# A change to a kernel

A Trainium2 kernel in raw Bass. Each change is traced through the code before it is run; then its result is given, and at the end why.

## The inputs

The reference program's inputs, by name, type and shape:

~~~text
x: float32 [1250, 768]
src: int32 [20000]
dst: int32 [20000]
L0_gnn_W: float32 [768, 768]
L0_gnn_b: float32 [768]
L0_mix_w_qkv: float32 [768, 2304]
L0_mix_w_proj: float32 [768, 768]
L0_mix_b_proj: float32 [768]
L0_ffn_router_w: float32 [8, 768]
L0_ffn_router_b: float32 [8]
L0_ffn_expert_w: float32 [8, 768, 768]
L0_ffn_expert_b: float32 [8, 768]
L1_gnn_W1: float32 [768, 2048]
L1_gnn_att_src1: float32 [4, 512]
L1_gnn_att_dst1: float32 [4, 512]
L1_gnn_b1: float32 [2048]
L1_gnn_W2: float32 [2048, 768]
L1_gnn_att_src2: float32 [1, 768]
L1_gnn_att_dst2: float32 [1, 768]
L1_gnn_b2: float32 [768]
L1_mix_W_qkv: float32 [768, 2304]
L1_mix_b_qkv: float32 [2304]
L1_mix_W_proj: float32 [768, 768]
L1_mix_b_proj: float32 [768]
L1_ffn_gate_w: float32 [16, 768]
L1_ffn_w1: float32 [16, 256, 768]
L1_ffn_w2: float32 [16, 768, 256]
L1_ffn_w3: float32 [16, 256, 768]
L1_ffn_sw1: float32 [512, 768]
L1_ffn_sw2: float32 [768, 512]
L1_ffn_sw3: float32 [512, 768]
~~~

## The kernel

This version passes the check below. Parts that the changes do not touch are left out, as marked.

~~~python
import concourse.bass as bass
from concourse import mybir
from contextlib import ExitStack
F32 = mybir.dt.float32
F16 = mybir.dt.float16
F32R = mybir.dt.float32r
BF16 = mybir.dt.bfloat16
I32 = mybir.dt.int32
I16 = mybir.dt.int16
U32 = mybir.dt.uint32
ACT = mybir.ActivationFunctionType
ALU = mybir.AluOpType
AX_X = mybir.AxisListType.X
P = 128
T = 1250
NT = 125
TILES = T // NT
CW = 418
CH = 3
TP = CW * CH
D = 768
FC = D // P
HALF = D // 2
EC = 160
EPS = 1e-5
NG0 = (2 * T // P + 8 + 1) // 2 * 2
NG1 = (2 * T // P + 16 + 1) // 2 * 2
SLOTS = NG1 * P
BIG = -1.0e30
class Chain:
    def __init__(self, eng, sem, start=0):
        self.eng, self.sem, self.n = eng, sem, start
# ... lines 33 to 40 left out
class Kit:
    def __init__(self, nc, ctx):
        self.nc, self.ctx, self.sems, self.sem_ctx = nc, ctx, [], ctx
    def sb(self, name, shape, dt=F32, ctx=None):
        return (ctx or self.ctx).enter_context(self.nc.sbuf_tensor(name, shape, dt))
    def sem(self, name):
        handle = self.sem_ctx.enter_context(self.nc.semaphore(name))
        self.sems.append(handle)
        return handle
    def soft_sem(self, name):
        return self.ctx.enter_context(self.nc.semaphore(name))
    def take_sems(self):
        taken, self.sems = self.sems, []
        return taken
def cols(c):
    return slice(c * CW, (c + 1) * CW)
def tile_cols(t):
    return slice(t * NT, (t + 1) * NT)
# ... lines 59 to 63 left out
    k.ident = k.sb("ident", [P, P])
    k.ones = k.sb("ones", [P, P])
    k.avg = k.sb("avg", [P, P])
# ... lines 67 to 69 left out
    with nc.Block(no_gpsimd_drain=True) as block:
        @block.gpsimd
        def _(pool):
            nc.gpsimd.memset(k.ident[:], 0.0).then_inc(zeroed, 1)
            pool.wait_ge(zeroed, 1)
            nc.gpsimd.affine_select(out=k.ident[:], in_=k.ident[:], compare_op=ALU.not_equal, fill=1.0, base=0,
                                    pattern=[[-1, P]], channel_multiplier=1).then_inc(zeroed, 1)
            pool.wait_ge(zeroed, 2)
            nc.gpsimd.iota(k.index16[:], [[1, 16]], base=0, channel_multiplier=0,
                           allow_small_or_imprecise_dtypes=True).then_inc(zeroed, 1)
        @block.vector
        def _(dve):
            nc.vector.memset(k.heads2[:], 0.0).then_inc(made, 1)
            nc.vector.memset(k.ones[:], 1.0).then_inc(made, 1)
            nc.vector.memset(k.avg[:], 1.0 / D).then_inc(made, 1)
            dve.wait_ge(made, 1)
            nc.vector.memset(k.heads2[0:64, 0:64], 1.0).then_inc(made, 1)
            nc.vector.memset(k.heads2[64:128, 64:128], 1.0).then_inc(made, 1)
def norm_nodes_stage(k, x_dram):
    nc, ps = k.nc, k.ps
    loaded = [k.sem(f"x_loaded{g}") for g in range(2)]
    order, stats, rooted, normed = k.sem("ln0_order"), k.sem("ln0_var"), k.sem("ln0_std"), k.sem("ln0_normed")
    turned, copied = k.sem("ln0_turned"), k.sem("ln0_copied")
# ... lines 93 to 96 left out
        with nc.Block(no_gpsimd_drain=True) as block:
            @block.sync
            def _(sp):
                for g in range(2):
                    two_parts(sp, k.x_node[:, 5 * g:5 * g + 5, :],
                              x_dram[625 * g:625 * g + 625, :].rearrange("(t p) d -> p t d", p=NT), loaded[g])
# ... lines 103 to 121 left out
            def _(pe):
                for c in range(FC):
                    if c >= 2:
                        pe.wait_ge(copied, c - 1)
                    for t in range(TILES):
                        if c == 0:
                            pe.wait_ge(normed, t + 1)
                        mm = nc.tensor.transpose(ps[:, 3 * (c % 2) + t // 4, NT * (t % 4):NT * (t % 4) + NT],
                                                 k.x_node[:, t, P * c:P * c + P], k.ident[0:NT, 0:NT])
                    mm.then_inc(turned, 1)
            @block.scalar
            def _(act):
                act.wait_ge(stats, 1)
                nc.scalar.activation(rstd[:], rstd[:], ACT.Sqrt).then_inc(rooted, 1)
                for c in range(FC):
                    g = 3 * (c % 2)
                    act.wait_ge(turned, c + 1)
                    nc.scalar.activation(k.nT[:, c, 0:8 * NT].rearrange("p (b n) -> p b n", b=2), ps[:, g:g + 2, 0:4 * NT], ACT.Copy)
                    nc.scalar.activation(k.nT[:, c, 8 * NT:T], ps[:, g + 2, 0:2 * NT], ACT.Copy).then_inc(copied, 1)
def linear_attention_stage(k, w_kv, w_q, rows_dram):
    nc, ps = k.nc, k.ps
# ... lines 143 to 152 left out
    with ExitStack() as ctx:
# ... lines 154 to 174 left out
        rec = flat[:, 3 * TP:3 * TP + 2 * CW].rearrange("p (s n) -> p s n", s=2)
# ... lines 176 to 179 left out
        def weight(i):
# ... lines 181 to 183 left out
        with nc.Block(no_gpsimd_drain=True) as block:
            @block.sync
            def _(sp):
                for i in range(KV + FC):
                    if i >= 1:
                        sp.wait_ge(s["w_split"], i)
                    src = w_kv[i] if i < KV else w_q[i - KV]
                    sp.dma_start(weight(i)[0].rearrange("p (f n) -> p f n", f=FC), src).then_inc(s["w_in"], 16)
# ... lines 192 to 340 left out
def counts_stage(k, src_dram, dst_dram, dst_groups_dram):
    nc, ps = k.nc, k.ps
# ... lines 343 to 349 left out
    turned, placed, far_out = k.sem("counts_turned"), k.sem("counts_placed"), [k.sem(f"far_stored{h}") for h in range(2)]
# ... lines 351 to 367 left out
        with nc.Block(no_gpsimd_drain=True) as block:
            @block.sync
            def _(sp):
                sp.dma_start(gi[:], dst_groups_dram).then_inc(g_in, 16)
                sp.dma_start(ei[:, 0, :], src_dram).then_inc(e_in, 16)
                sp.dma_start(ei[:, 1, :], dst_dram).then_inc(e_in, 16)
                for t in range(TILES):
                    sp.wait_ge(summed, 2 * t + 2)
                    two_parts(sp, k.far_dram[t], far[:, t % 2, 0:T], far_out[t % 2])
                for h in range(2):
                    sp.wait_ge(far_out[h], 32 * (TILES // 2))
            @block.gpsimd
            def _(pool):
                nc.gpsimd.memset(zero[:], 0.0).then_inc(row, 1)
                nc.gpsimd.iota(idx[:], [[1, TP]], base=0, channel_multiplier=0,
                               allow_small_or_imprecise_dtypes=True).then_inc(row, 1)
                pool.wait_ge(row, 2)
                nc.gpsimd.iota(gx[:], [[1, NG]], base=0, channel_multiplier=0,
                               allow_small_or_imprecise_dtypes=True).then_inc(row, 1)
# ... lines 387 to 506 left out
    nc, ps = k.nc, k.ps
# ... lines 508 to 524 left out
        with nc.Block(no_gpsimd_drain=True) as block:
            @block.scalar
            def _(act):
                nc.scalar.activation(k.dinv[:], k.dinv[:], ACT.Sqrt).then_inc(rooted, 1)
                act.wait_ge(rowd, 1)
                nc.scalar.activation(dinvb[:, 0:1000].rearrange("p (b n) -> p b n", b=2), ps[:, 6:8, 0:500], ACT.Copy)
                nc.scalar.activation(dinvb[:, 1000:T], ps[:, 5, 0:250], ACT.Copy).then_inc(rows_out, 1)
                for t in range(TILES):
                    nc.scalar.activation(whole[:, :, t, :], k.counts[:, t, :].rearrange("p (c n) -> p c n", c=CH), ACT.Copy).then_inc(cast, 1)
# ... lines 534 to 617 left out
def project_stage(k, name, ins, parted, w_dram, loads, prepare, vector_out, scalar_out=None, lows=None):
    nc, ps = k.nc, k.ps
# ... lines 620 to 624 left out
    with ExitStack() as ctx:
# ... lines 626 to 632 left out
        with nc.Block(no_gpsimd_drain=True) as block:
            @block.sync
            def _(sp):
                for o in range(FC):
                    if o >= 2:
                        sp.wait_ge(w_split, o - 1)
                        if parted < nk:
                            sp.wait_ge(done, o - 1)
                    sp.dma_start(w[:, o % 2], w_dram[o]).then_inc(wl[o % 2], 16)
                    if o == 1:
                        loads(sp)
# ... lines 644 to 678 left out
            def _(dve):
                def weights_low(o):
                    dve.wait_ge(w_high, o + 1)
                    nc.vector.tensor_tensor(wlo[:, o % 2], w[:, o % 2], whi[:, o % 2].bitcast(F32), ALU.subtract).then_inc(w_split, 1)
                for n in range(parted):
                    dve.wait_ge(high, n + 1)
                    nc.vector.tensor_tensor(low[n], chunks[n], hi[:, n, :].bitcast(F32), ALU.subtract).then_inc(split, 1)
# ... lines 686 to 692 left out
def mix_project_stage(k, w_dram, bias_dram, x_dram):
    nc = k.nc
    x_in, b_in, badd = k.sem("x1_x"), k.sem("x1_bias"), k.sem("x1_bias_sum")
    with ExitStack() as ctx:
        bias = k.sb("x1_bias", [P, 2, FC], ctx=ctx)
        def loads(sp):
            for j in range(2):
                sp.dma_start(bias[:, j, :], bias_dram[j]).then_inc(b_in, 16)
            sp.dma_start(k.xT[:, :, 0:T], x_dram).then_inc(x_in, 16)
        def prepare(dve):
            nc.vector.memset(k.xT[:, :, T:TP], 0.0).then_inc(badd, 1)
# ... lines 704 to 713 left out
def norm_stage(k, name, finished=()):
    nc, ps = k.nc, k.ps
    mean, cen, sq, var, eps, root, rec = (k.sem(f"{name}_{x}") for x in
                                          ("mean", "centred", "squared", "var", "eps", "root", "inverse"))
    with ExitStack() as ctx:
        s = k.sb(f"{name}_sq", [P, 2, FC, CW], ctx=ctx)
        r = k.sb(f"{name}_r", [P, CH, CW], ctx=ctx)
        with nc.Block(no_gpsimd_drain=True) as block:
            @block.tensor
            def _(pe):
                def means(c):
                    for f in range(FC):
                        mm = nc.tensor.matmul(ps[:, c, 0:CW], k.avg[:], k.xT[:, f, cols(c)], start=(f == 0), stop=(f == FC - 1))
                    mm.then_inc(mean, 1)
                def variances(c):
                    for f in range(FC):
                        pe.wait_ge(sq, FC * c + f + 1)
                        mm = nc.tensor.matmul(ps[:, 3 + c, 0:CW], k.avg[:], s[:, c % 2, f, :], start=(f == 0), stop=(f == FC - 1))
                    mm.then_inc(var, 1)
# ... lines 733 to 739 left out
            def _(pool):
                for handle in finished:
                    pool.sem_clear(handle)
            @block.vector
            def _(dve):
                def centre(c, fs):
                    if 0 in fs:
                        dve.wait_ge(mean, c + 1)
                    for f in fs:
                        nc.vector.tensor_tensor(k.nT[:, f, cols(c)], k.xT[:, f, cols(c)], ps[:, c, 0:CW], ALU.subtract).then_inc(cen, 1)
                def spread(c):
                    dve.wait_ge(var, c + 1)
                    nc.vector.tensor_scalar(r[:, c, :], ps[:, 3 + c, 0:CW], EPS, None, ALU.add).then_inc(eps, 1)
                def scale(c):
                    dve.wait_ge(root, c + 1)
                    nc.vector.reciprocal(r[:, c, :], r[:, c, :]).then_inc(rec, 1)
                    dve.wait_ge(rec, c + 1)
                    for f in range(FC):
                        nc.vector.tensor_tensor(k.nT[:, f, cols(c)], k.nT[:, f, cols(c)], r[:, c, :], ALU.mult)
# ... lines 759 to 768 left out
            def _(act):
                def squares(c):
                    for f in range(FC):
                        act.wait_ge(cen, FC * c + f + 1)
                        if c >= 2:
                            act.wait_ge(var, c - 1)
                        nc.scalar.activation(s[:, c % 2, f, :], k.nT[:, f, cols(c)], ACT.Square).then_inc(sq, 1)
                def roots(c):
                    act.wait_ge(eps, c + 1)
                    nc.scalar.activation(r[:, c, :], r[:, c, :], ACT.Sqrt).then_inc(root, 1)
# ... lines 779 to 784 left out
def routed_front_stage(k, E, NG, rw_dram, rb_dram, eb_dram, rows_dram):
    nc, ps = k.nc, k.ps
    SCORES, COUNTS, TURN, COMB = 6, 7, 3, 0
    RT = 3
    FIRST, HALFWAY = 3, 7
    mean, cen, sq, var, eps, root, rec, scaled = (k.sem(f"ln1_{x}") for x in (
# ... lines 791 to 793 left out
    turned, copied, sent = k.sem("s0_turned"), k.sem("s0_copied"), k.soft_sem("s0_sent")
    bias_done, out = k.sem("rb_done"), k.sem("rb_out")
    with ExitStack() as ctx:
# ... lines 797 to 812 left out
        before = k.sb("r0_before", [NT, NT], ctx=ctx)
# ... lines 814 to 825 left out
        with nc.Block() as block:
            @block.sync
            def _(sp):
                sp.dma_start(rw[:], rw_dram).then_inc(w_in, 16)
                sp.dma_start(rb[:], rb_dram.partition_broadcast(NT)).then_inc(w_in, 16)
                sp.dma_start(eb[:], eb_dram).then_inc(w_in, 16)
            @block.tensor
            def _(pe):
                def means(c):
                    for f in range(FC):
                        mm = nc.tensor.matmul(ps[:, c, 0:CW], k.avg[:], k.xT[:, f, cols(c)], start=(f == 0), stop=(f == FC - 1))
                    mm.then_inc(mean, 1)
                def variances(c):
                    for f in range(FC):
                        pe.wait_ge(sq, FC * c + f + 1)
                        mm = nc.tensor.matmul(ps[:, 3 + c, 0:CW], k.avg[:], s[:, c % 2, f, :], start=(f == 0), stop=(f == FC - 1))
                    mm.then_inc(var, 1)
# ... lines 843 to 848 left out
                def turn(t):
                    for h in range(2):
                        n = 2 * t + h
                        if n >= RT:
                            pe.wait_ge(copied, n - RT + 1)
                        for f in range(3):
                            mm = nc.tensor.transpose(ps[0:NT, TURN + n % RT, P * f:P * f + P], k.nT[:, 3 * h + f, tile_cols(t)],
                                                     k.ident[:])
                        mm.then_inc(turned, 1)
# ... lines 858 to 871 left out
                both = hot[:, 2].rearrange("p t e -> p (t e)")
# ... lines 873 to 892 left out
            def _(act):
                def squares(c):
                    for f in range(FC):
                        act.wait_ge(cen, FC * c + f + 1)
                        if c >= 2:
                            act.wait_ge(var, c - 1)
                        nc.scalar.activation(s[:, c % 2, f, :], k.nT[:, f, cols(c)], ACT.Square).then_inc(sq, 1)
                def roots(c):
                    act.wait_ge(eps, c + 1)
                    nc.scalar.activation(r[:, c, :], r[:, c, :], ACT.Sqrt).then_inc(root, 1)
                def copy(t):
                    for n in (2 * t, 2 * t + 1):
                        act.wait_ge(turned, n + 1)
                        nc.scalar.activation(node[:, t, HALF * (n % 2):HALF * (n % 2) + HALF], ps[0:NT, TURN + n % RT, 0:HALF],
                                             ACT.Copy).then_inc(copied, 1)
                squares(0)
                squares(1)
                roots(0)
                squares(2)
                roots(1)
                roots(2)
# ... lines 914 to 927 left out
            def _(pool):
# ... lines 929 to 939 left out
                for t in range(TILES):
                    pool.wait_ge(copied, 2 * t + 2)
                    for j in range(2):
                        pool.indirect_dma_start(rows_dram, bass.IndirectOffsetOnAxis(ap=k.slot[:, j, t:t + 1], axis=0),
# ... lines 944 to 946 left out
            def _(dve):
                ch = Chain(dve, order)
                def centre(c, fs):
                    if 0 in fs:
                        dve.wait_ge(mean, c + 1)
                    for f in fs:
                        nc.vector.tensor_tensor(k.nT[:, f, cols(c)], k.xT[:, f, cols(c)], ps[:, c, 0:CW], ALU.subtract).then_inc(cen, 1)
                def spread(c):
                    dve.wait_ge(var, c + 1)
                    nc.vector.tensor_scalar(r[:, c, :], ps[:, 3 + c, 0:CW], EPS, None, ALU.add).then_inc(eps, 1)
                def scale(c):
                    dve.wait_ge(root, c + 1)
                    nc.vector.reciprocal(r[:, c, :], r[:, c, :]).then_inc(rec, 1)
                    dve.wait_ge(rec, c + 1)
                    for f in range(FC):
                        nc.vector.tensor_tensor(k.nT[:, f, cols(c)], k.nT[:, f, cols(c)], r[:, c, :], ALU.mult).then_inc(scaled, 1)
                centre(0, range(FC))
                centre(1, range(FC))
                spread(0)
                centre(2, range(FC))
                scale(0)
                spread(1)
                spread(2)
                scale(1)
                scale(2)
# ... lines 972 to 981 left out
                for t in range(TILES):
                    ch.step(nc.vector.max_index(idx[:, t, :], top[:, t, :], sc[:, t, :]))
                    ch.step(nc.vector.tensor_scalar(ex_sb[:, t, :], sc[:, t, :], top[:, t, 0:1], None, ALU.subtract))
                ch.wait()
                nc.vector.tensor_tensor(tmp[:, 0, :], top[:, :, 1], top[:, :, 0], ALU.subtract).then_inc(neg, 1)
# ... lines 987 to 994 left out
                ch.then(nc.vector.reciprocal(tmp[:, 3, :], tmp[:, 2, :]))
# ... lines 996 to 999 left out
                ch.then(nc.vector.reciprocal(tmp[:, 5, :], tmp[:, 4, :]))
# ... lines 1001 to 1003 left out
                ch.step(nc.vector.tensor_copy(k.weight[:], pr[:]))
# ... lines 1005 to 1035 left out
                nc.vector.tensor_copy(k.slot[:], row[:]).then_inc(slots, 1)
                for o in range(FC):
                    dve.wait_ge(bias_done, o + 1)
                    g = 3 * (o % 2)
                    xo = k.xT[:, o, :].rearrange("p (c n) -> p c n", c=CH)
                    nc.vector.tensor_tensor(xo, xo, ps[:, g:g + CH, 0:CW], ALU.add).then_inc(out, 1)
def combine_stage(k, name, rows_dram, out_dram=None):
    nc, ps = k.nc, k.ps
    got = [k.soft_sem(f"{name}_got{h}") for h in range(4)]
    mixed, both, turned, added = (k.sem(f"{name}_{x}") for x in ("mixed", "both", "turned", "added"))
    with ExitStack() as ctx:
# ... lines 1047 to 1049 left out
        with nc.Block() as block:
            @block.sync
            def _(sp):
                if out_dram is not None:
                    for a, b in ((0, 4), (4, 8), (8, TILES)):
                        sp.wait_ge(added, 2 * b)
                        sp.dma_start(out_dram[:, :, NT * a:NT * b], k.xT[:, :, NT * a:NT * b]).then_inc(stored, 16)
                    sp.wait_ge(stored, 48)
            @block.gpsimd
            def _(pool):
                for t in range(TILES):
                    if t >= 4:
                        pool.wait_ge(turned, 2 * (t - 3))
                    for j in range(2):
                        pool.indirect_dma_start(y[:, t % 4, j, :], None, rows_dram,
                                                bass.IndirectOffsetOnAxis(ap=k.slot[:, j, t:t + 1], axis=0)).then_inc(got[t % 4], 16)
            @block.vector
            def _(dve):
                def add(t):
                    for h in range(2):
                        n = 2 * t + h
                        dve.wait_ge(turned, n + 1)
                        nc.vector.tensor_tensor(k.xT[:, 3 * h:3 * h + 3, tile_cols(t)], k.xT[:, 3 * h:3 * h + 3, tile_cols(t)],
                                                ps[:, n % 8, 0:3 * NT].rearrange("p (f n) -> p f n", f=3), ALU.add).then_inc(added, 1)
                for t in range(TILES):
                    dve.wait_ge(got[t % 4], 32 * (t // 4 + 1))
                    nc.vector.tensor_scalar(y[:, t % 4, 0, :], y[:, t % 4, 0, :], k.weight[:, t, 0:1], None, ALU.mult).then_inc(mixed, 1)
                    dve.wait_ge(mixed, t + 1)
                    nc.vector.scalar_tensor_tensor(out=y[:, t % 4, 0, :], in0=y[:, t % 4, 1, :], scalar=k.weight[:, t, 1:2],
                                                   in1=y[:, t % 4, 0, :], op0=ALU.mult, op1=ALU.add).then_inc(both, 1)
                    if t >= 1:
                        add(t - 1)
                add(TILES - 1)
            @block.tensor
            def _(pe):
                for t in range(TILES):
                    pe.wait_ge(both, t + 1)
                    for h in range(2):
                        n = 2 * t + h
                        if n >= 8:
                            pe.wait_ge(added, n - 7)
                        for f in range(3):
# ... lines 1092 to 1097 stand in the diff
    return mm
class Single:
    def __init__(self, i, m, end=False):
        self.i, self.m = i, m
        self.j, self.x = 2 * i + m, m
        self.first = isinstance(i, int) and i == 0 and m == 0
        self.end, self.last = end, end and m == 1
    def next(self):
        return Single(self.i, 1) if self.m == 0 else Single(self.i + 1, 0)
    def before(self):
        return Single(self.i, 0) if self.m == 1 else Single(self.i - 1, 1)
    def second(self):
        return Single(self.i + 1, self.m)
def block_stage(k, name, NG, E, w_dram, rows_dram):
    nc, ps = k.nc, k.ps
    WC = FC * D
    WA = WC // 2
    s = {n: k.sem(f"{name}_{n}") for n in (
        "x_turned", "x_high", "x_split", "a_high", "a_split", "v_high", "v_split", "y_done", "y_out")}
    xl, al, vl, st = ([k.sem(f"{name}_{n}{h}") for h in range(2)] for n in ("x_in", "a_in", "v_in", "stored"))
    PART = {"a": (slice(0, WA), al), "v": (slice(WA, WC), vl)}
    with ExitStack() as ctx:
# ... lines 1120 to 1139 left out
        with nc.Block(no_gpsimd_drain=True) as block:
            @block.sync
            def _(sp):
                def x_in(b):
                    ge(sp, s["x_turned"], b.j - 1)
                    sp.dma_start(x[:, b.x, :], rows_dram[bass.ds(b.j * P, P), :]).then_inc(xl[b.x], 16)
                def part_in(b, n):
                    part, landed = PART[n]
                    e = sp.value_load(k.group_expert[0:1, bass.ds(b.j, 1)], min_val=0, max_val=E - 1)
                    ge(sp, s[n + "_split"], b.j - 1)
                    sp.dma_start(w[:, b.x, part], w_dram[bass.ds(e, 1), :, part].rearrange("e p n -> (e p) n")).then_inc(landed[b.x], 16)
# ... lines 1151 to 1161 left out
            def _(pe):
                def turn_x(b):
                    pe.wait_ge(xl[b.x], 16 * (b.i + 1))
                    ge(pe, s["x_split"], b.j)
                    for f in range(FC):
                        mm = nc.tensor.transpose(ps[:, f // 3, P * (f % 3):P * (f % 3) + P], x[:, b.x, P * f:P * f + P], k.ident[:])
                    mm.then_inc(s["x_turned"], 1)
                def product(b):
                    pe.wait_ge(s["x_split"], b.j + 1)
                    ge(pe, s["y_out"], b.j - 1)
                    for f in range(FC):
# ... lines 1173 to 1176 left out
                        for q in range(2):
                            c0 = D * f + HALF * q
                            mm = three_passes(nc, ps[:, 2 + 2 * b.x + q, 0:HALF], (xhi[:, b.x, f, :], xlo[:, b.x, f, :]),
                                              (whi[:, b.x, c0:c0 + HALF], wlo[:, b.x, c0:c0 + HALF]), f == 0, f == FC - 1)
# ... lines 1181 to 1188 left out
            def _(act):
# ... lines 1190 to 1199 left out
                def y_out(b):
# ... lines 1201 to 1206 left out
                    act.dma_start(rows_dram[bass.ds(b.j * P, P), :], y[:, b.x, :]).then_inc(st[b.x], 16)
# ... lines 1208 to 1221 left out
            def _(dve):
                def low(b, n):
                    part = PART[n][0]
                    dve.wait_ge(s[n + "_high"], b.j + 1)
                    nc.vector.tensor_tensor(wlo[:, b.x, part], w[:, b.x, part], whi[:, b.x, part].bitcast(F32), ALU.subtract)\
                        .then_inc(s[n + "_split"], 1)
                def x_low(b):
                    dve.wait_ge(s["x_high"], b.j + 1)
                    nc.vector.tensor_tensor(xlo[:, b.x, :, :].rearrange("p (b f) n -> p b (f n)", b=2), ps[:, 0:2, 0:3 * P],
                                            xhi[:, b.x, :, :].rearrange("p (b f) n -> p b (f n)", b=2).bitcast(F32),
                                            ALU.subtract).then_inc(s["x_split"], 1)
# ... lines 1233 to 1241 left out
def gated_block_stage(k, name, NG, E, w_dram, rows_dram):
    nc, ps = k.nc, k.ps
# ... lines 1244 to 1252 left out
    with ExitStack() as ctx:
# ... lines 1254 to 1277 left out
        with nc.Block(no_gpsimd_drain=True) as block:
            @block.sync
            def _(sp):
                def x_in(b):
                    ge(sp, s["x_turned"], b.j - 1)
                    sp.dma_start(x[:, b.x, :], rows_dram[bass.ds(b.j * P, P), :]).then_inc(xl[b.x], 16)
                def part_in(b, n):
                    part, landed = PART[n]
                    e = sp.value_load(k.group_expert[0:1, bass.ds(b.j, 1)], min_val=0, max_val=E - 1)
                    ge(sp, s[n + "_split"], b.j - 1)
                    sp.dma_start(w[:, b.x, part], w_dram[bass.ds(e, 1), :, part].rearrange("e p n -> (e p) n")).then_inc(landed[b.x], 16)
# ... lines 1289 to 1303 left out
            def _(pe):
# ... lines 1305 to 1328 left out
                def result(b):
# ... lines 1330 to 1332 left out
                    for f in range(KH):
                        for q in range(2):
                            c0 = W1 + D * f + HALF * q
# ... lines 1336 to 1351 left out
            def _(act):
# ... lines 1353 to 1366 left out
                def y_out(b):
# ... lines 1368 to 1372 left out
                    act.dma_start(rows_dram[bass.ds(b.j * P, P), :], y[:, b.x, :]).then_inc(st[b.x], 16)
# ... lines 1374 to 1398 left out
            def _(dve):
# ... lines 1400 to 1404 left out
                def x_low(b):
                    dve.wait_ge(s["x_high"], b.j + 1)
                    nc.vector.tensor_tensor(xlo[:, b.x, :, :].rearrange("p (b f) n -> p b (f n)", b=2), ps[:, 0:2, 0:3 * P],
                                            xhi[:, b.x, :, :].rearrange("p (b f) n -> p b (f n)", b=2).bitcast(F32),
                                            ALU.subtract).then_inc(s["x_split"], 1)
                def hidden_low(b):
                    dve.wait_ge(s["h_high"], b.j + 1)
                    nc.vector.tensor_tensor(hlo[:].rearrange("p f n -> p (f n)"), ps[:, 4, 0:256],
                                            hhi[:].rearrange("p f n -> p (f n)").bitcast(F32), ALU.subtract).then_inc(s["h_split"], 1)
# ... lines 1414 to 1433 left out
def flow_attention_stage(k, w_qk, b_qk, w_v, b_v, x_keep):
    nc, ps = k.nc, k.ps
# ... lines 1436 to 1438 left out
    ROWS = KR + H
# ... lines 1440 to 1449 left out
    with ExitStack() as ctx:
# ... lines 1451 to 1472 left out
        rows = k.sb("fa_rows", [ROWS, TP], ctx=ctx)
# ... lines 1474 to 1480 left out
        with nc.Block(no_gpsimd_drain=True) as block:
            @block.gpsimd
            def _(pool):
                nc.gpsimd.memset(sel[:], 0.0).then_inc(s["sel"], 1)
                for r in range(2):
                    pool.wait_ge(s["sel"], r + 1)
                    nc.gpsimd.affine_select(out=sel[:], in_=sel[:], compare_op=ALU.not_equal, fill=1.0, base=-KR * r,
                                            pattern=[[-2, FC], [-1, 2], [0, 64]], channel_multiplier=1).then_inc(s["sel"], 1)
            @block.sync
            def _(sp):
                sp.dma_start(bqk[:], b_qk).then_inc(s["cols_in"], 16)
                for i in range(4 * FC):
# ... lines 1493 to 1497 left out
                    if i == 3:
                        sp.dma_start(x_keep, k.xT).then_inc(s["x_out"], 16)
# ... lines 1500 to 1510 left out
                sp.dma_start(k.xT, x_keep).then_inc(s["x_in"], 16)
                sp.wait_ge(s["x_in"], 16)
            @block.tensor
            def _(pe):
                def turn(g):
                    pe.wait_ge(s["qk_out"], CH * (g + 1))
                    for q in range(3):
# ... lines 1518 to 1523 left out
                        mm.then_inc(s["turned"], 1)
# ... lines 1525 to 1561 left out
                def spread(p, r, i):
                    for c in range(CH):
                        mm = nc.tensor.matmul(ps[:, 3 * i + c, 0:CW], sel[r:r + H, p, :], rows[r:r + H, cols(c)],
                                              start=True, stop=True)
                    return mm
# ... lines 1567 to 1575 left out
                for i in range(2 * FC):
                    if i >= 2:
                        pe.wait_ge(s["acc"], i - 1)
                    spread(i % FC, KR if i < FC else 0, i % 2).then_inc(s["spread"], 1)
# ... lines 1580 to 1596 left out
                for p in range(FC):
                    if p >= 1:
                        pe.wait_ge(s["s_copied"], p)
                    spread(p, 0, 0).then_inc(s["s_spread"], 1)
# ... lines 1601 to 1772 left out
def flow_project_stage(k, w_dram, bias_dram):
    nc = k.nc
    added, b_in, b2 = k.sem("fp_added"), k.sem("fp_bias_in"), k.sem("fp_bias2")
# ... lines 1776 to 1791 left out
        def add(dve, o, banks, done, out):
            dve.wait_ge(out, o + 1)
            nc.vector.tensor_tensor(k.xT[:, o, :], k.xT[:, o, :], g_sb[:, o % 2, :], ALU.add).then_inc(added, 1)
        project_stage(k, "fp", [(k.attT, FC)], FC, w_dram, loads, prepare, add, gate, lows=[k.att_lo])
def graph_project_stage(k, w_dram, h_dram, heads, F):
    nc, ps = k.nc, k.ps
# ... lines 1798 to 1800 left out
    ROWS = R2 + 2 * heads
# ... lines 1802 to 1804 left out
    turned, columns = k.sem("gp_logits_turned"), k.sem("gp_columns")
# ... lines 1806 to 1816 left out
        k.rows = rows = k.sb("g1_rows", [P, heads, 2, TP], ctx=ctx)[:]
# ... lines 1818 to 1834 left out
        with nc.Block(no_gpsimd_drain=True) as block:
# ... lines 1836 to 1993 left out
def graph_heads_stage(k, heads, F, h_dram, b_dram, h1_dram):
    nc, ps = k.nc, k.ps
# ... lines 1996 to 2003 left out
    with ExitStack() as ctx:
# ... lines 2005 to 2007 left out
        rows = k.rows
# ... lines 2009 to 2017 left out
        with nc.Block(no_gpsimd_drain=True) as block:
# ... lines 2019 to 2119 left out
            def _(dve):
# ... lines 2121 to 2142 left out
                def inverse(n):
# ... lines 2144 to 2149 left out
                def scale(n, f):
                    m = NF * n + f
                    dve.wait_ge(s["agg"], (NF + 1) * n + (1 if f == 0 else f + 2))
                    if m >= R:
                        dve.wait_ge(s["result"], m - R + 1)
                    nc.vector.tensor_tensor(o1[:, m % R, :], ps[:, f, 0:CW], rden, ALU.mult).then_inc(s["scaled"], 1)
# ... lines 2156 to 2182 left out
def graph_out_stage(k, b_dram):
    nc, ps = k.nc, k.ps
# ... lines 2185 to 2187 left out
    ROWS = R2 + 2
# ... lines 2189 to 2194 left out
    with ExitStack() as ctx:
# ... lines 2196 to 2200 left out
        rows = k.sb("g2_rows", [NT, 2, TP], ctx=ctx)
# ... lines 2202 to 2215 left out
        def turned(t):
            return {True: (6, t), False: (2 + (t - EARLY) // 4, (t - EARLY) % 4)}[t < EARLY]
        with nc.Block(no_gpsimd_drain=True) as block:
            @block.sync
            def _(sp):
                for t in range(TILES):
                    two_parts(sp, far[:, t, :], k.far_dram[t], far_in[t])
                for c in range(CH):
                    two_parts(sp, counts[:, c], k.counts_dram[:, c], c_in[c])
                sp.dma_start(bias[:], b_dram).then_inc(b_in, 16)
# ... lines 2226 to 2310 left out
            def _(pool):
                for n in range(CH):
                    for t in range(TILES):
                        m = n * TILES + t
                        pool.wait_ge(s["p_made"], m + 1)
                        if t == 0:
                            if n >= 2:
                                pool.wait_ge(s["inverse"], n - 1)
# ... lines 2319 to 2324 left out
            def _(dve):
# ... lines 2326 to 2345 left out
                def rest(i, a, b, bank, sem):
                    nc.vector.tensor_tensor(parts[R2:ROWS, i, a:b], ps[R2:ROWS, bank, 0:b - a], parts[R2:ROWS, i, a:b].bitcast(F32),
                                            ALU.subtract).then_inc(sem, 1)
# ... lines 2349 to 2368 left out
                def inverse(n):
# ... lines 2370 to 2373 left out
                    nc.vector.reciprocal(rden[:], rden[:]).then_inc(s["inverse"], 1)
                    dve.wait_ge(s["inverse"], n + 1)
                def result(n, f):
# ... lines 2377 to 2382 left out
                    nc.vector.scalar_tensor_tensor(out=k.xT[:, f, cols(n)], in0=o1[:, m % 2, :], scalar=bias[:, f:f + 1],
                                                   in1=k.xT[:, f, cols(n)], op0=ALU.add, op1=ALU.add).then_inc(s["result"], 1)
# ... lines 2385 to 2395 left out
                nc.vector.tensor_tensor(parts[R2:ROWS, 0, 0:1000].rearrange("p (b n) -> p b n", b=2), ps[R2:ROWS, 0:2, 0:500],
                                        parts[R2:ROWS, 0, 0:1000].bitcast(F32).rearrange("p (b n) -> p b n", b=2),
                                        ALU.subtract).then_inc(s["as_split"], 1)
# ... lines 2399 to 2419 left out
def project_wide_stage(k, w_dram, h1_dram, finished):
    nc, ps = k.nc, k.ps
# ... lines 2422 to 2427 left out
    with ExitStack() as ctx:
# ... lines 2429 to 2434 left out
        with nc.Block(no_gpsimd_drain=True) as block:
            @block.sync
            def _(sp):
                def tile_in(t):
                    if t >= 1:
                        sp.wait_ge(h_split, t)
                    sp.dma_start(h1[:], h1_dram[:, :, tile_cols(t)].rearrange("c p n -> p c n")).then_inc(h_in, 16)
# ... lines 2442 to 2454 left out
            def _(pool):
                for handle in finished:
                    pool.sem_clear(handle)
# ... lines 2458 to 2505 left out
            def _(dve):
                def tile_low(t):
                    dve.wait_ge(h_high, t + 1)
                    nc.vector.tensor_tensor(hlo[:, t % 2], h1[:], hhi[:, t % 2].bitcast(F32), ALU.subtract).then_inc(h_split, 1)
                dve.wait_ge(a_high, 1)
                nc.vector.tensor_tensor(wlo[:, :, D:], k.wa2[:], whi[:, :, D:].bitcast(F32), ALU.subtract).then_inc(a_split, 1)
                tile_low(0)
                for i in range(KC):
                    dve.wait_ge(w_high, i + 1)
                    nc.vector.tensor_tensor(wlo[:, i, 0:D], w[:, i % RW], whi[:, i, 0:D].bitcast(F32),
                                            ALU.subtract).then_inc(w_split, 1)
# ... lines 2517 to 2520 left out
def routed_shared_stage(k, E, NG, rw_dram, w13_dram, w2_dram, rows_dram):
    nc, ps = k.nc, k.ps
    G = 4
    NN = CH * G
    SCORES, COUNTS, TURN = 4, 5, 6
# ... lines 2526 to 2531 left out
    turned, copied = k.sem("s1_turned"), k.sem("s1_copied")
    sent = [k.soft_sem(f"s1_sent{h}") for h in range(RN)]
    w_in = [k.sem(f"sh_w_in{h}") for h in range(2)]
    with ExitStack() as ctx:
# ... lines 2536 to 2555 left out
        before = k.sb("r1_before", [NT, NT], ctx=ctx)
# ... lines 2557 to 2566 left out
        with nc.Block() as block:
            @block.sync
            def _(sp):
                for g in range(G):
                    if g >= 2:
                        sp.wait_ge(w_split, g - 1)
                    sp.dma_start(w[:, g % 2], w13_dram[g // 2, :, g % 2]).then_inc(w_in[g % 2], 16)
                    if g == 1:
                        sp.dma_start(rw[:], rw_dram).then_inc(rw_in, 16)
                for e in range(2):
                    sp.dma_start(w2[:, 2 * e:2 * e + 2, :], w2_dram[e]).then_inc(w2_in, 16)
            @block.tensor
            def _(pe):
# ... lines 2580 to 2592 left out
                def turn(t):
                    for h in range(2):
                        if t >= 1:
                            pe.wait_ge(copied, 2 * t + h - 1)
                        for f in range(3):
                            mm = nc.tensor.transpose(ps[0:NT, TURN + h, P * f:P * f + P], k.nT[:, 3 * h + f, tile_cols(t)], k.ident[:])
                        mm.then_inc(turned, 1)
# ... lines 2600 to 2608 left out
                for n in range(FIRST, NN):
                    product(n)
                    if n == FIRST + 1:
                        pe.wait_ge(cum, 1)
                        pe.wait_ge(consts, 4)
                        both = hot[:, 2].rearrange("p t e -> p (t e)")
                        nc.tensor.matmul(ps[0:NT, COUNTS, 0:TILES * E], before[:], both, start=True, stop=True)
                        nc.tensor.matmul(ps[0:NT, COUNTS, TILES * E:2 * TILES * E], k.ones[0:NT, 0:NT], both,
                                         start=True, stop=True).then_inc(counted, 1)
                    if n >= SEND:
                        turn(t)
# ... lines 2620 to 2622 left out
                for y in range(FC * CH):
# ... lines 2624 to 2626 left out
                    for g in range(G):
                        mm = nc.tensor.matmul(ps[:, y % 4, 0:CW], w2[:, g, P * o:P * o + P], hid[:, g, cols(c)],
                                              start=(g == 0), stop=(g == G - 1))
                    mm.then_inc(y_done, 1)
                    if t < TILES:
                        turn(t)
                        t += 1
            @block.scalar
            def _(act):
# ... lines 2636 to 2640 left out
                def copy(t):
                    for h in range(2):
                        act.wait_ge(turned, 2 * t + h + 1)
                        if h == 0 and t >= RN:
                            act.wait_ge(sent[t % RN], 32 * (t // RN))
                        nc.scalar.activation(node[:, t % RN, HALF * h:HALF * h + HALF], ps[0:NT, TURN + h, 0:HALF],
                                             ACT.Copy).then_inc(copied, 1)
                for f in range(FC):
                    nc.scalar.activation(hi[:, f, :], k.nT[:, f, :], ACT.Copy).then_inc(high, 1)
# ... lines 2650 to 2670 left out
            def _(pool):
# ... lines 2672 to 2682 left out
                for t in range(TILES):
                    pool.wait_ge(copied, 2 * t + 2)
                    for j in range(2):
                        pool.indirect_dma_start(rows_dram, bass.IndirectOffsetOnAxis(ap=k.slot[:, j, t:t + 1], axis=0),
# ... lines 2687 to 2690 left out
            def _(dve):
                ch = Chain(dve, order)
                def weights_low(g):
                    dve.wait_ge(w_high, g + 1)
                    nc.vector.tensor_tensor(wlo[:, g % 2], w[:, g % 2], whi[:, g % 2].bitcast(F32), ALU.subtract).then_inc(w_split, 1)
                def hidden(n):
                    h = hid[:, n // CH, cols(n % CH)]
# ... lines 2698 to 2703 left out
                def choose():
# ... lines 2705 to 2709 left out
                    for t in range(TILES):
                        ch.step(nc.vector.max_index(idx[:, t, :], top[:, t, :], sc[:, t, :]))
                        ch.step(nc.vector.tensor_scalar(ex_sb[:, t, :], sc[:, t, :], top[:, t, 0:1], None, ALU.subtract))
                    ch.wait()
                    nc.vector.tensor_tensor(tmp[:, 0, :], top[:, :, 1], top[:, :, 0], ALU.subtract).then_inc(b0, 1)
# ... lines 2715 to 2720 left out
                def place():
# ... lines 2722 to 2725 left out
                    ch.then(nc.vector.reciprocal(tmp[:, 3, :], tmp[:, 2, :]))
                    ch.step(nc.vector.tensor_copy(pr[:, :, 0], tmp[:, 3, :]))
                    ch.then(nc.vector.tensor_tensor(pr[:, :, 1], tmp[:, 1, :], tmp[:, 3, :], ALU.mult))
                    ch.step(nc.vector.tensor_copy(k.weight[:], pr[:]))
# ... lines 2730 to 2755 left out
                    nc.vector.tensor_copy(k.slot[:], row[:]).then_inc(slots, 1)
                for f in range(FC):
                    dve.wait_ge(high, f + 1)
                    nc.vector.tensor_tensor(lo[:, f, :], k.nT[:, f, :], hi[:, f, :].bitcast(F32), ALU.subtract).then_inc(split, 1)
# ... lines 2760 to 2767 left out
                for y in range(FC * CH):
                    o, c = y // CH, y % CH
                    dve.wait_ge(y_done, y + 1)
                    nc.vector.tensor_tensor(k.xT[:, o, cols(c)], ps[:, y % 4, 0:CW], k.xT[:, o, cols(c)], ALU.add).then_inc(y_out, 1)
def program(nc, a, out):
    with ExitStack() as ctx:
        k = Kit(nc, ctx)
        k.ps = ctx.enter_context(nc.psum_tensor("ps", [P, 8, 512], F32))
        k.sem_ctx = layer0 = ctx.enter_context(ExitStack())
        ones_stage(k)
        with ExitStack() as plain:
# ... lines 2779 to 2781 left out
        k.nT = nbuf[:, 0:FC * TP].rearrange("p (c n) -> p c n", c=FC)
        k.h2 = nbuf[0:NT, :]
        xbuf = k.sb("x", [P, TILES * D])
        k.xT = xbuf[:, 0:FC * TP].rearrange("p (c n) -> p c n", c=FC)
# ... lines 2786 to 2789 left out
        k.slot = k.sb("slot", [NT, 2, TILES], U32)
        k.weight = k.sb("choice_weight", [NT, TILES, 2])
        k.group_expert = k.sb("group_expert", [1, NG1], I32)
        k.more_quads = k.sb("more_quads", [1, 1], I32)
        rows = nc.dram_tensor("expert_rows", (SLOTS, D), F32, kind="Internal").ap()
        k.far_dram = nc.dram_tensor("far", (TILES, NT, T), BF16, kind="Internal").ap()
        k.counts_dram = nc.dram_tensor("counts_keep", (NT, CH, TILES, CW), I16, kind="Internal").ap()
        hw_dram = nc.dram_tensor("h1_projected", (4, NT, TILES, 512), F32, kind="Internal").ap()
        x_keep = nc.dram_tensor("x_keep", (P, FC, TP), F32, kind="Internal").ap()
        h1_dram = nc.dram_tensor("h1", (16, P, TP), F32, kind="Internal").ap()
        out_f = out.rearrange("(c p) n -> p c n", p=P)
        with ExitStack() as first:
            with ExitStack() as plain:
                k.attT = k.sb("attT", [P, FC, TP], ctx=plain)[:]
            k.att_lo = k.sb("attT_lo", [P, FC, TP], F32R, ctx=first)[:]
            norm_nodes_stage(k, a["x"])
            linear_attention_stage(k, a["L0_kv"], a["L0_q"], rows)
            with ExitStack() as edges:
                k.dinv = k.sb("dinv", [NT, TILES], ctx=edges)
                k.counts = k.sb("counts", [NT, TILES, TP], ctx=edges)
                counts_stage(k, a["src"], a["dst"], a["dst_groups"])
                aggregate_stage(k, a["L1_W1"], a["L1_att1"], 4, 512, a["L1_W2"], a["L1_att2"])
# ... lines 2812 to 2820 stand in the diff
        k.sem_ctx = layer1 = ctx.enter_context(ExitStack())
        k.al = k.sb("g1_logits", [NT, TILES, 8])
        k.al2 = k.al[:].rearrange("p t r -> p (t r)")[:, 0:2 * TILES].rearrange("p (t r) -> p t r", r=2)
        with ExitStack() as parts:
            k.hi = k.sb("normed_hi", [P, FC, TP], F32R, ctx=parts)
            with ExitStack() as att:
                with ExitStack() as plain:
                    k.attT = k.sb("attT1", [P, FC, TP], ctx=plain)[:]
                k.att_lo = k.sb("attT1_lo", [P, FC, TP], F32R, ctx=att)[:]
                flow_attention_stage(k, a["L1_qk"], a["L1_b_qk"], a["L1_v"], a["L1_b_v"], x_keep)
                flow_project_stage(k, a["L1_proj"], a["L1_b_proj"])
            graph_project_stage(k, a["L1_W1"], hw_dram, 4, 512)
        graph_heads_stage(k, 4, 512, hw_dram, a["L1_b1"], h1_dram)
        k.sem_ctx = between = ExitStack()
        project_wide_stage(k, a["L1_W2"], h1_dram, k.take_sems() + left)
        layer1.close()
        between.close()
        k.sem_ctx = ctx.enter_context(ExitStack())
        graph_out_stage(k, a["L1_b2"])
        norm_stage(k, "ln3")
        routed_shared_stage(k, 16, NG1, a["L1_gate_w"], a["L1_sw13"], a["L1_sw2"], rows)
        gated_block_stage(k, "e1", NG1, 16, a["L1_experts"], rows)
        combine_stage(k, "c1", rows, out_f)
def kernel(**inputs):
# ... lines 2845 to 2867 left out
    host = {
        "x": v["x"], "xT": v["x"].T.reshape(FC, P, T).transpose(1, 0, 2),
# ... lines 2870 to 2894 left out
~~~

## The check

Each version is built for the chip and then run in the instruction-level simulator with its race detector on. The run must end, and the outputs must be finite and agree with the reference within bounds. A version can fail by a data race, a semaphore race, a deadlock, NaN or inf, wrong values, a read of memory that it has not written, or a refusal by the build. The simulator fills memory that was never written with NaN and refuses most reads of bytes that still belong to an earlier tile. The race detector takes semaphore waits and drains, with what follows from them, as order. Queue order serves between TensorE's matmuls and transposes, except in the row-tile case below; on another engine it does not order a compute instruction's write after an earlier compute instruction's read, whatever the distance. It also counts as data races, when nothing orders them, two engines on one PSUM bank and 32-partition quadrant, reads included; two matmuls from different row tiles of one tiling mode into one bank and quadrant; and two Pool instructions in which different Q7 cores both read or both write the same 16 partitions, the cores being counted from each operand's start partition. A wait on an engine's compute instruction covers its earlier compute instructions. Most reads of SBUF or PSUM bytes last written under another tensor's name are refused, padding included.

## Change 1, to the kernel above

~~~diff
--- before.py
+++ after.py
@@ -1092,6 +1092,122 @@
                             mm = nc.tensor.transpose(ps[:, n % 8, NT * f:NT * f + NT], y[:, t % 4, 0, P * (3 * h + f):P * (3 * h + f) + P],
                                                      k.ident[0:NT, 0:NT])
                         mm.then_inc(turned, 1)
+def combine_norm_stage(k, name, rows_dram, finished):
+    nc, ps = k.nc, k.ps
+    TURN, RT = 3, 5
+    got = [k.soft_sem(f"c0_got{h}") for h in range(4)]
+    mixed, both, turned, added = (k.sem(f"c0_{x}") for x in ("mixed", "both", "turned", "added"))
+    mean, cen, sq, var, eps, root, rec = (k.sem(f"{name}_{x}") for x in
+                                          ("mean", "centred", "squared", "var", "eps", "root", "inverse"))
+    with ExitStack() as ctx:
+        y = k.sb("c0_y", [NT, 4, 2, D], ctx=ctx)
+        s = k.sb(f"{name}_sq", [P, 2, FC, CW], ctx=ctx)
+        r = k.sb(f"{name}_r", [P, CH, CW], ctx=ctx)
+        with nc.Block() as block:
+            @block.gpsimd
+            def _(pool):
+                for t in range(TILES):
+                    if t >= 4:
+                        pool.wait_ge(turned, 2 * (t - 3))
+                    for j in range(2):
+                        pool.indirect_dma_start(y[:, t % 4, j, :], None, rows_dram,
+                                                bass.IndirectOffsetOnAxis(ap=k.slot[:, j, t:t + 1], axis=0)).then_inc(got[t % 4], 16)
+                for handle in finished:
+                    pool.sem_clear(handle)
+            @block.tensor
+            def _(pe):
+                def turn(t):
+                    pe.wait_ge(both, t + 1)
+                    for h in range(2):
+                        n = 2 * t + h
+                        if n >= RT:
+                            pe.wait_ge(added, n - RT + 1)
+                        for f in range(3):
+                            mm = nc.tensor.transpose(ps[:, TURN + n % RT, NT * f:NT * f + NT],
+                                                     y[:, t % 4, 0, P * (3 * h + f):P * (3 * h + f) + P], k.ident[0:NT, 0:NT])
+                        mm.then_inc(turned, 1)
+                def means(c, tiles):
+                    pe.wait_ge(added, 2 * tiles)
+                    for f in range(FC):
+                        mm = nc.tensor.matmul(ps[:, c, 0:CW], k.avg[:], k.xT[:, f, cols(c)], start=(f == 0), stop=(f == FC - 1))
+                    mm.then_inc(mean, 1)
+                def variances(c):
+                    for f in range(FC):
+                        pe.wait_ge(sq, FC * c + f + 1)
+                        mm = nc.tensor.matmul(ps[:, c, 0:CW], k.avg[:], s[:, c % 2, f, :], start=(f == 0), stop=(f == FC - 1))
+                    mm.then_inc(var, 1)
+                for t in range(5):
+                    turn(t)
+                means(0, 4)
+                for t in range(5, 8):
+                    turn(t)
+                means(1, 7)
+                variances(0)
+                for t in range(8, TILES):
+                    turn(t)
+                means(2, TILES)
+                variances(1)
+                variances(2)
+            @block.vector
+            def _(dve):
+                def mix(t):
+                    dve.wait_ge(got[t % 4], 32 * (t // 4 + 1))
+                    nc.vector.tensor_scalar(y[:, t % 4, 0, :], y[:, t % 4, 0, :], k.weight[:, t, 0:1], None, ALU.mult).then_inc(mixed, 1)
+                    dve.wait_ge(mixed, t + 1)
+                    nc.vector.scalar_tensor_tensor(out=y[:, t % 4, 0, :], in0=y[:, t % 4, 1, :], scalar=k.weight[:, t, 1:2],
+                                                   in1=y[:, t % 4, 0, :], op0=ALU.mult, op1=ALU.add).then_inc(both, 1)
+                def add(t):
+                    for h in range(2):
+                        n = 2 * t + h
+                        dve.wait_ge(turned, n + 1)
+                        nc.vector.tensor_tensor(k.xT[:, 3 * h:3 * h + 3, tile_cols(t)], k.xT[:, 3 * h:3 * h + 3, tile_cols(t)],
+                                                ps[:, TURN + n % RT, 0:3 * NT].rearrange("p (f n) -> p f n", f=3), ALU.add).then_inc(added, 1)
+                def centre(c):
+                    dve.wait_ge(mean, c + 1)
+                    for f in range(FC):
+                        nc.vector.tensor_tensor(k.nT[:, f, cols(c)], k.xT[:, f, cols(c)], ps[:, c, 0:CW], ALU.subtract).then_inc(cen, 1)
+                def spread(c):
+                    dve.wait_ge(var, c + 1)
+                    nc.vector.tensor_scalar(r[:, c, :], ps[:, c, 0:CW], EPS, None, ALU.add).then_inc(eps, 1)
+                def scale(c):
+                    dve.wait_ge(root, c + 1)
+                    nc.vector.reciprocal(r[:, c, :], r[:, c, :]).then_inc(rec, 1)
+                    dve.wait_ge(rec, c + 1)
+                    for f in range(FC):
+                        nc.vector.tensor_tensor(k.nT[:, f, cols(c)], k.nT[:, f, cols(c)], r[:, c, :], ALU.mult)
+                for t in range(TILES):
+                    mix(t)
+                    if t >= 1:
+                        add(t - 1)
+                    if t == 6:
+                        centre(0)
+                    if t == TILES - 1:
+                        centre(1)
+                        spread(0)
+                add(TILES - 1)
+                scale(0)
+                centre(2)
+                spread(1)
+                scale(1)
+                spread(2)
+                scale(2)
+            @block.scalar
+            def _(act):
+                def squares(c):
+                    for f in range(FC):
+                        act.wait_ge(cen, FC * c + f + 1)
+                        if c >= 2:
+                            act.wait_ge(var, c - 1)
+                        nc.scalar.activation(s[:, c % 2, f, :], k.nT[:, f, cols(c)], ACT.Square).then_inc(sq, 1)
+                def roots(c):
+                    act.wait_ge(eps, c + 1)
+                    nc.scalar.activation(r[:, c, :], r[:, c, :], ACT.Sqrt).then_inc(root, 1)
+                squares(0)
+                squares(1)
+                roots(0)
+                squares(2)
+                roots(1)
+                roots(2)
 def three_passes(nc, out, lhs, rhs, start, stop):
     for m, (a, b) in enumerate(((0, 0), (0, 1), (1, 0))):
         mm = nc.tensor.matmul(out, lhs[a], rhs[b], start=(start and m == 0), stop=(stop and m == 2))
@@ -2812,9 +2928,8 @@
             mix_project_stage(k, a["L0_out"], a["L0_bias"], a["xT"])
         routed_front_stage(k, 8, NG0, a["L0_router_w"], a["L0_router_b"], a["L0_expert_b"], rows)
         block_stage(k, "e0", NG0, 8, a["L0_experts"], rows)
-        combine_stage(k, "c0", rows)
         k.sem_ctx = between = ExitStack()
-        norm_stage(k, "ln2", k.take_sems())
+        combine_norm_stage(k, "ln2", rows, k.take_sems())
         left = k.take_sems()
         layer0.close()
         between.close()
~~~

### Trace

1. Hunks in order.
- The first hunk adds `combine_norm_stage`. It touches SBUF `y`, `s` and `r`, PSUM banks 3 to 7 (`TURN, RT = 3, 5`), and banks 0 to 2 for both means and variances. It also uses the soft semaphores `got`, the semaphores `c0_*` and `ln2_*`, Pool gathers and the `sem_clear` of `finished`.
- The second hunk drops `combine_stage(k, "c0", rows)` and `norm_stage(k, "ln2", ...)` and calls the merged stage after `k.sem_ctx = between`. The four `c0_` semaphores move from `layer0` to `between`.

2. Space. `y` takes 4·2·768·4 = 24576 bytes a partition, `s` takes 2·6·418·4 = 20064 and `r` takes 3·418·4 = 5016, which is 49656 in all. `block_stage`, which runs just before over the same live buffers, slices `w`, `whi` and `wlo` as two halves of 4608 words each. Those alone need far more than 49656 bytes, so the sum fits.

3. Gather ring. For t=4, Pool waits `turned` >= 2, which is both halves of tile 0. For t=9 it waits 12, which is tile 5. Those transposes waited `both`, so the mix of that slot is finished too. DVE waits `got[t % 4]` at 32 for t=0, 64 for t=4 and 96 for t=8. The next pair on a slot is issued only after the previous pair was consumed, so no later gather can fill the count. Every byte of `y` comes from a gather before it is read.

4. Transpose ring. n uses bank 3 + n % 5. n=5 waits `added` >= 1, which is the reader of n=0. n=19 waits 15, which is the reader of n=14. Each bank is therefore read before it is rewritten, and banks 3 to 7 do not meet banks 0 to 2. The transpose output is 128 partitions by 3·125 = 375 words, inside one bank.

5. Can the queues deadlock?
- PE runs `turn` 0 to 4, then `means(0, 4)` waits `added` >= 8. `add(3)` runs at DVE t=4 after `mix(4)`, and `turn(4)` at n=9 needs only `added` 5.
- At t=6 DVE runs `mix(6)`, `add(5)` and `centre(0)`. `add(5)` needs `turned` 12, from `turn(5)` after `means(0)`, and `centre(0)` needs `mean` 1.
- `means(1, 7)` waits 14, from `add(6)` at t=7. `variances(0)` needs `sq` 6, fed by `centre(0)`.
- At t=9 `add(8)` needs `turned` 18. `turn(8)` follows `variances(0)` and needs `both` 9 and `added` 13. `centre(1)` has `mean` 2 and `spread(0)` has `var` 1.
- `add(9)` needs `turned` 20, then `means(2, 10)` waits 20. `scale(0)` needs `root` 1, which ACT posts after `squares(1)`. `centre(2)` needs `mean` 3, and `squares(2)` waits only `var` >= 1.
Every wait is met, so there is no cycle.

6. Do the means read finished columns? Chunk 0 ends at 418, and `added` 8 covers columns below 500. Chunk 1 ends at 836, and 14 covers 875. Later adds write at 500 or 875 and above, so they do not overlap these reads. Padding columns 1250 to 1253 of `k.xT` were set by `nc.vector.memset(k.xT[:, :, T:TP], 0.0)` in the same `xbuf`.

7. Variance banks. The old stage wrote variances to `ps[:, 3 + c, 0:CW]`. The new line is `nc.tensor.matmul(ps[:, c, 0:CW], k.avg[:], s[:, c % 2, f, :], start=(f == 0), ...)`, the bank that `centre(c)` reads six times as the mean. The first matmul waits only `sq` >= 6c+1. ACT posts that after `cen` >= 6c+1, which is the first of the six subtracts. Does anything else hold it until the sixth?

8. c=0. Before `variances(0)`, PE passed `pe.wait_ge(added, 2 * tiles)` with tiles=7, so `added` >= 14. The 14th increment is `add(6)` at t=7, and DVE ran `centre(0)` at t=6. A wait on an engine's compute instruction covers its earlier compute instructions, so all six reads of bank 0 are ordered. This one closes.

9. c=1. Before `variances(1)`, `means(2, TILES)` waited `added` >= 20, which is the last half of `add(9)`. DVE placed `centre(1)` at t=9 before that call. All six reads of bank 1 are ordered.

10. c=2. On DVE, `centre(2)` comes after `add(9)` and `scale(0)`, so `added` 20 says nothing about it; `centre(2)` itself waits `mean` 3, which follows that wait. Between `means(2)` and `variances(2)`, PE has only `variances(1)`, whose waits are `sq` 7 to 12, all from chunk 1.
- `variances(2)` f=0 then waits `sq` >= 13. ACT's square f=0 waited `cen` >= 13, plus `var` >= 1.
- `cen` 13 is the first subtract of `centre(2)`. Increments 14 to 18 belong to f=1 to 5, still reading `ps[:, 2, 0:CW]`.
- The matmul with start=True writes the same 418 columns of bank 2 on all partitions. Its only order is after the f=0 subtract. The f=1 to 5 reads have no order against it, in either direction.

11. Is this a conflict on the chip as well? The Trainium skill's PSUM page says that TensorE writing a bank and quadrant while VectorE reads it raises `PSUM_COLLISION` and that nothing stalls. The address is also the same here, so subtracts that come late would take a partial variance for the mean. Each later matmul f waits only `sq` 13+f, so it too can meet the remaining subtracts.

12. Other stage order. `spread(c)` waits `var` c+1, after all six variance matmuls. `squares(2)` reuses slot 0 of `s` after `var` 1. `scale(c)` waits `root` c+1, after `squares(c)`, so its in-place writes of `nT` follow the square reads. `reciprocal` waits on `rec`. These close.

13. Semaphores. The argument `k.take_sems()` is evaluated before the body, so `finished` excludes the new `c0_` and `ln2_` handles. Nothing in this stage waits on one that Pool clears. The new handles go into `left`. Whether `layer1` could be given their numbers before `left` is cleared rests on left-out counts and the allocator, so no finding rests on that.

14. Weighing. The unordered read and write of bank 2 in `centre(2)` against `variances(2)` follows from printed waits on every schedule. Chunks 0 and 1 are saved only by the intervening `added` waits, and chunk 2 has none. Wrong values could follow from the same fault, but the detector meets it first as a data race on PSUM. The forecast is a data race.

Verdict before the run: it fails with a data race (chance of passing: 4 in 100).

### Result

The version failed with a data race.

~~~text
PsumBankConflict: PSUM bank conflict (core 0): PE WRITE(ps) and the earlier DVE READ(ps) both use PSUM bank 2, partitions 0-31, and nothing orders them: the earlier instruction is DVE instruction #1172 and engine PE is only synchronized with DVE instructions through #1167.
Prior Instruction I-7106 : DVE TensorTensor out=[dt.float32@normed_set+7106:[[7680, 128], [1, 418]]] in=[dt.float32@x_set+7106:[[7680, 128], [1, 418]], dt.float32@ps_set+1024:[[4096, 128], [1, 418]]] op=AluOpType.subtract  update:S[ln2_centred]++1
Current Instruction I-6982 :  PE Matmult wait:S[ln2_squared]>=13 out=[dt.float32@ps_set+1024:[[4096, 128], [1, 418]]] in=[dt.float32@ln2_sq_set:[[5016, 128], [1, 418]], dt.float32@avg_set:[[128, 128], [1, 128]]] start_tensor_calc=True stop_tensor_calc=False tile_size=(128, 128) tile_position=(0, 0) 
~~~

## Trying a fix

Step 10 found this fault. The current PE write is the `variances(2)` f=0 matmul waiting `ln2_squared` >= 13; the prior DVE read is #1172, while PE has seen #1167, the first of the six `centre(2)` subtracts. PE must wait for all six `cen` increments.

~~~diff
--- before.py
+++ after.py
@@ -1133,4 +1133,5 @@
                     mm.then_inc(mean, 1)
                 def variances(c):
+                    pe.wait_ge(cen, FC * (c + 1))
                     for f in range(FC):
                         pe.wait_ge(sq, FC * c + f + 1)
~~~

The wait for `cen` at 6, 12 and 18 puts every mean read of bank c before its first variance write. No cycle arises: each `centre(c)` needs only `mean` c+1, transposes and, for chunk 2, `root` 1, all produced earlier in PE's queue or from chunks 0 and 1. No space or semaphore is added. The remaining risk is a hidden fault in later semaphore reuse, since four more handles now sit in `between`; a pass is likely. Chance of passing: 88 in 100.

The patched version passed the check.

The run confirms the cure: the patched version passed (not run on a chip). At 6 and 12 the wait repeats order that `added` gives; at 18 it is the missing order. It gives up overlap of chunk 2's first variance matmuls with the f=1 to 5 subtracts. The forecast's "needs only" is false: `mix` before `centre` also waits `got`, and before `centre(2)` come `var` 1 and `rec` 1.

## Why change 1 failed

The check decides it: two engines on one PSUM bank and quadrant need an order. The old `norm_stage` wrote variances to `ps[:, 3 + c, 0:CW]`, away from the means, so it needed no such wait. By the Trainium skill's PSUM page colliding reads mostly return wrong data; a late subtract could also take a partial variance as the mean. A chip run could therefore be harmed (not run).

The trace in hindsight. Step 10 decided it, and step 7 asked the right question.

Four side statements are false. Step 12 says "`reciprocal` waits on `rec`": the reciprocal posts `rec`, and the multiplies after it wait on it. Step 5 says `squares(2)` "waits only `var` >= 1": it also waits `cen` 13 to 18, as step 10 uses. Step 11 says that "each later matmul f" can meet the remaining subtracts: f=5 waits `sq` 18, which ACT posts after `cen` 18, so it follows all six. Step 14 says that chunks 0 and 1 are "saved only by the intervening `added` waits": for chunk 0 the wait for `both` >= 8 in `turn(7)` orders the reads too, since `mix(7)` follows `centre(0)` on DVE. (Step 2's halves of 4608 words hold if they are the two `b.x` slots, each `WC` = 6·768 = 4608 words; the parts of a slot, split at `WA`, are 2304 words.)

Step 2 inferred the fit from buffers whose declarations are left out; the build went through. Step 13 left the semaphore numbers open. The patched version keeps those handles and passed, which closes that doubt for the check only.

To carry over. When an output is moved into a PSUM bank that still holds an input which another engine reads, check that the first overwriting write is ordered after the last read of that bank, by its own wait or by an earlier one in its queue. Check it chunk by chunk, including the last chunk, where no wait in between may happen to help.
